# A change to a kernel

A Trainium2 kernel in raw Bass. Each change is traced through the code before it is run; then its result is given, and at the end why.

## The inputs

From the reference program:

~~~python
kernel_name = 'mk_xattn_ffn_d1_seqx_r4_f78b94'
~~~

The reference program's inputs, by name, type and shape:

~~~text
x: float32 [4, 512, 256]
ctx_1024: float32 [4, 1024, 256]
mask_BxS2_ik0: int32 [4, 1024]
L0_xattn_w_q: float32 [256, 256]
L0_xattn_w_k: float32 [256, 256]
L0_xattn_w_v: float32 [256, 256]
L0_xattn_w_o: float32 [256, 256]
L0_ffn_ln1_weight: float32 [256]
L0_ffn_ln1_bias: float32 [256]
L0_ffn_ln2_weight: float32 [256]
L0_ffn_ln2_bias: float32 [256]
L0_ffn_qkv_weight: float32 [384, 256]
L0_ffn_proj_weight: float32 [256, 256]
L0_ffn_router_weight: float32 [8, 256]
L0_ffn_moe_w1: float32 [8, 256, 512]
L0_ffn_moe_w2: float32 [8, 512, 256]
~~~

## The kernel

This version passes the check below. Parts that the changes do not touch are left out, as marked.

~~~python
import numpy as np
import collections
import concourse.bass as bass
from concourse import mybir
from contextlib import ExitStack
F32 = mybir.dt.float32
F32R = mybir.dt.float32r
BF16 = mybir.dt.bfloat16
I32 = mybir.dt.int32
U32 = mybir.dt.uint32
ALU = mybir.AluOpType
ACT = mybir.ActivationFunctionType
AX = mybir.AxisListType
P = 128
B, SQ, SK, D = 4, 512, 1024, 256
H, DK = 16, 16
KC = D // P
QT, KT = SQ // P, SK // P
NT = B * QT
# ... lines 20 to 32 left out
def attention_order():
    def maxes(quad):
        return [("max", quad, hp, qt, kh) for hp in range(2) for qt in range(QT) for kh in range(2)] + [("nm", quad), ("mxt", quad)]
    before = [("rate", 0), ("xn", 0), ("w", "q"), ("c", 0, 1), ("w", "k"), ("xT", 0), ("k", 0, 1, 0), ("k", 0, 1, 1), ("rope", 0, 1), ("c", 0, 0),
# ... lines 37 to 58 left out
    def place(time):
# ... lines 60 to 62 left out
        first, last = when(max(8 * (quad - 1) - LEAD, 0)), when(8 * quad - LEAD)
# ... lines 64 to 78 left out
    after = [("moments", 0), ("out", QUADS - 1), ("oT", B - 1), ("oP", B - 1, 0), ("oP", B - 1, 1)]
    order = before + [j for now in steps for what, j in now if what in ("job", "finish")] + after
    index = {j: n for n, j in enumerate(order)}
    assert len(index) == len(timed) + len(before) + len(after)
    for b in range(1, B):
        assert index[("xT", b)] < index[("out", 4 * (b - 1))]
        assert b < 2 or index[("oT", b - 2)] < index[("xn", b)] and index[("oP", b - 2, 1)] < index[("xT", b)]
        assert index[("q", b, 1)] < index.get(("oT", b - 1), len(order))
        assert all(index[("v", b - 1, g, 1)] < index[("c", b, g)] for g in range(2))
    return order, index, before, steps, after
def cross_attention(nc, ctx, io, xt, wide, narrow, values, ident, mv1, split_dram):
    order, index, before, group_steps, after = attention_order()
    def sb(name, shape, dt=F32):
        return ctx.enter_context(nc.sbuf_tensor(name, shape, dt))
    def sem(name):
        return ctx.enter_context(nc.semaphore(name))
# ... lines 95 to 99 left out
    keep = [sb(f"keep{i}", [P, 512]) for i in range(2)]
    stats = sb("stats", [P, NT, 6])
# ... lines 102 to 104 left out
    rstd = sb("rstd", [P, NT])
# ... lines 106 to 125 left out
    ones = outT[0:2, :]
# ... lines 127 to 132 left out
    x_in = [sem(f"x_in{b}") for b in range(B)]
    w_in = {w: sem(f"w{w}_in") for w in "qkvo"}
    ident_in, mask_in = sem("ident_in"), sem("mask_in")
    tab_in = [sem(f"tab_in{i}") for i in range(2)]
    c_in, first_in, quad_in = sem("c_in"), sem("first_in"), sem("quad_in")
    ones_set, ones_in, mask_set = sem("ones_set"), sem("ones_in"), sem("mask_set")
    shut_out = [sem(f"shut_out{b}") for b in range(B)]
    keep_in = [sem(f"keep_in{i}") for i in range(2)]
    stack_in = [sem(f"stack_in{i}") for i in range(3)]
    split_in, split_out = [[sem(f"split_{n}{i}") for i in range(3)] for n in ("in", "out")]
    maxrow_in = [sem(f"maxrow_in{i}") for i in range(2)]
    turned_out = [sem(f"turned_out{i}") for i in range(3)]
    values_prepared = sem("values_prepared")
    var_set, std_set = sem("var_set"), sem("std_set")
    dve_step, pool_step = sem("dve_step"), sem("pool_step")
    pe_done, dve_done, act_done, pool_done = sem("pe_done"), sem("dve_done"), sem("act_done"), sem("pool_done")
    score_ready, exp_done, pv_done, outT_set = sem("score_ready"), sem("exp_done"), sem("pv_done"), sem("outT_set")
# ... lines 150 to 173 left out
    for now in group_steps:
# ... lines 175 to 178 left out
    def by_pe(j):
        return pe_done, pe_no[j]
    def by_act(j):
        return act_done, act_no[j]
# ... lines 183 to 195 left out
        return by_act(j) if in_ring(j) and not (j[0] in ("q", "k") and turned_by_dve(j)) else by_dve(j)
# ... lines 197 to 213 left out
    def kept(j):
# ... lines 215 to 354 left out
    def _(pool):
        steps = [0]
        def step(ins):
            steps[0] += 1
            ins.then_inc(pool_step, 1)
        def settle():
            pool.wait_ge(pool_step, steps[0])
# ... lines 362 to 371 left out
        for j in order:
# ... lines 373 to 384 left out
            else:
                b, part = j[1:]
# ... lines 387 to 397 left out
        def fetch(n):
            src, chunks, cols, _ = pieces[n]
# ... lines 400 to 420 left out
    def _(act):
        def load_weight(w):
            act.dma_start(wraw[w], io["w" + w].rearrange("(k p) n -> p k n", p=P)).then_inc(w_in[w], 16)
        load_weight("q")
        load_weight("k")
        act.dma_start(ident[:, :], io["ident"]).then_inc(ident_in, 16)
        for w in "vo":
            load_weight(w)
        def job(j):
            kind = j[0]
            if kind == "rate":
                tiles = slice(0, QT) if j[1] == 0 else slice(QT, NT)
# ... lines 433 to 436 left out
            if kind == "w":
                act.wait_ge(w_in[j[1]], 16)
                nc.scalar.activation(w_hi[j[1]][:, :, :], wraw[j[1]], ACT.Copy).then_inc(act_done, 1)
                return
            act.wait_ge(*by_pe(j))
            slot = slot_of(j)
            if kind in ("xT", "oT"):
# ... lines 444 to 446 left out
                dst, src = xT_hi[:, :, :], slot[:, :, :]
            elif kind in ("q", "k"):
                b, part, eo = (j[1], 2, j[2]) if kind == "q" else j[1:]
# ... lines 450 to 452 left out
                dst, src = turn_a[set_of(b, part)][:, eo, :], slot
            elif kind == "v":
# ... lines 455 to 460 left out
                dst, src = vaug[b % 2][:, kt:kt + 2, :, 0:DK], slot.rearrange("p (k h d) -> p k h d", k=2, h=H)
            else:
# ... lines 463 to 465 left out
                dst, src = mxp[:, :], slot[0:8, :]
            nc.scalar.activation(dst, src, ACT.Copy).then_inc(act_done, 1)
        def exponential(n):
# ... lines 469 to 471 left out
            nc.scalar.activation(probs[:, n % NP, :], narrow[ring_no["score", n] % 3][:, :], ACT.Exp, scale=DK ** -0.5).then_inc(exp_done, 1)
        def take_out(quad):
            act.wait_ge(pv_done, 8 * (quad + 1))
            if quad >= 1:
                act.wait_ge(*by_pe(("out", quad - 1)))
            nc.scalar.activation(outT[:, :], values[:, :], ACT.Copy).then_inc(outT_set, 1)
        for j in before:
            job(j)
        act.wait_ge(ones_in, 12 * 16)
        act.wait_ge(*sets_stored(("rope", 0, 2)))
        for w in ("v", "o"):
            act.wait_ge(*by_pool(("w", w)))
        for now in group_steps:
            for what, j in now:
                if what == "score":
                    exponential(j)
                elif what == "weigh" and j % 8 == 7:
                    take_out(j // 8)
                elif what in ("job", "finish"):
                    job(j)
        take_out(QUADS - 1)
        for j in after:
            job(j)
    @block.vector
    def _(dve):
        steps = [0]
        def step(ins):
            steps[0] += 1
            ins.then_inc(dve_step, 1)
        def settle():
            dve.wait_ge(dve_step, steps[0])
# ... lines 503 to 520 left out
        for j in order:
# ... lines 522 to 565 left out
            elif kind == "rope":
                b, part = j[1:]
# ... lines 568 to 617 left out
    def _(pe):
        pe.wait_ge(ident_in, 16)
        def product(out, left, right, part=None):
# ... lines 621 to 713 left out
        def score(n):
# ... lines 715 to 721 left out
            nc.tensor.matmul(narrow[ring_no["score", n] % 3][:, :], kst[u % 3][r:r + R_ALL, h, P * kt:P * kt + P],
                             qst[u % 3][r:r + R_ALL, h, :], start=True, stop=True).then_inc(score_ready, 1)
# ... lines 724 to 739 left out
        for now in group_steps:
# ... lines 741 to 754 left out
E_, F, EH = 8, 512, 4
FC = F // P
REP = H // EH
QKV = D + 2 * EH * DK
LEAST = -3.4028234663852886e38
# ... lines 760 to 770 stand in the diff
        needs[item] = [i for i in after if i[1] >= 0]
    for j in range(QT):
        add(("first", j), ("rates", 0), ("T", j - 1, KC - 1))
        add(("keep", j), ("rates", 0), ("res", j - 2), ("n2", j - 2), ("qkvout", j, B - 1))
        for k in range(KC):
            add(("T", j, k), ("first", j), ("Thi", j, 0) if k else ("Thi", j - 1, KC - 1))
            add(("Thi", j, k), ("T", j, k), ("qkv", j - 1, B - 1), ("Tlo", j - 1, k))
# ... lines 778 to 784 stand in the diff
            add(("qkvout", j, s), ("qkv", j, s), ("mix", j - 2, B - 1), ("v0", j - 2))
# ... lines 786 to 795 left out
        add(("shares", j), ("exps", j))
        add(("res", j), ("hadd", j, 1), ("hadd", j, 0))
# ... lines 798 to 810 stand in the diff
        ready = [i for i in needs if i not in ended and all(n in ended for n in needs[i])]
        def begin(i):
            return max([free[work[i[0]][0]]] + [ended[n] + 0.25 for n in needs[i]])
        item = min(ready, key=lambda i: (begin(i), i[1]))
        engine, cost = work[item[0]]
        free[engine] = ended[item] = begin(item) + cost
        order.append((begin_of(ended, item, cost), item))
# ... lines 818 to 824 stand in the diff
    def sb(name, shape, dt=F32):
        return ctx.enter_context(nc.sbuf_tensor(name, shape, dt))
# ... lines 827 to 837 stand in the diff
    stats = sb("stats2", [P, B, 6])
# ... lines 839 to 868 stand in the diff
    proj_bank = narrow[2]
    router_bank, rank_bank, total_bank = values[:, 0:B * E_], values[:, B * E_:2 * B * E_], values[:, 2 * B * E_:2 * B * E_ + E_]
    xv = xt[:, :, :].rearrange("p (s t) d -> p s t d", s=B)
# ... lines 872 to 884 stand in the diff
            if item[0] in kinds:
# ... lines 886 to 889 left out
    def by_pe(*item):
        return pe_done, pe_no[item]
    def by_act(*item):
        return act_done, act_no[item]
    def by_dve(*item):
        return dve_done, dve_no[item]
    def shared(j, s, a):
# ... lines 897 to 902 stand in the diff
    @block.sync
    def _(sp):
        def load_expert(e):
            for i, (hi, lo) in enumerate((w1, w2)):
                for n, dst in enumerate((hi, lo)):
                    sp.dma_start(dst[:, e, :, :].rearrange("p k n -> p (k n)").bitcast(F32), split_dram[("w1", "w2")[i]][e][n]).then_inc(expert_in, 16)
        sp.dma_start(lncol[:, :, :], io["lncol"]).then_inc(first_in, 16)
# ... lines 910 to 936 stand in the diff
    @block.gpsimd
    def _(pool):
        sum_rows = out.rearrange("(s t p) d -> t p s d", s=B, p=P)
        for item in order:
            if item[0] == "res":
                j = item[1]
                pool.wait_ge(*by_dve("hadd", j, 0))
                pool.wait_ge(*by_dve("hadd", j, 1))
                pool.wait_ge(x_out, 16 * QT)
                pool.dma_start(sum_rows[j], hs[j % 2][:, :, :], accum_op=ALU.add).then_inc(sum_out[j], 16)
# ... lines 947 to 957 stand in the diff
            kind = item[0]
            if kind == "root":
                j, r = item[1:]
                act.wait_ge(*by_dve(("moments", "again", "stats")[r], j))
                if r < 2:
                    nc.scalar.activation(std1[:, :, :], var1[:, :, :], ACT.Sqrt).then_inc(act_done, 1)
                else:
                    nc.scalar.activation(std[:, :], varc[:, :], ACT.Sqrt).then_inc(act_done, 1)
            elif kind == "first":
                j = item[1]
                act.wait_ge(*by_dve("rates", 0))
                if j > 0:
                    act.wait_ge(*by_pe("T", j - 1, KC - 1))
# ... lines 971 to 999 left out
            elif kind == "Ahi":
                j, c = item[1:]
                act.wait_ge(*by_pe("ao", j, B - 1))
                if j > 0:
                    act.wait_ge(*by_pe("proj", j - 1, B - 1))
                nc.scalar.activation(aT_hi[:, c, :], ao_banks[c], ACT.Copy).then_inc(act_done, 1)
            elif kind == "keep":
                j = item[1]
                if j > 1:
                    act.wait_ge(*by_act("n2", j - 2))
# ... lines 1010 to 1012 left out
                last.then_inc(act_done, 1)
# ... lines 1014 to 1031 stand in the diff
    @block.vector
    def _(dve):
        steps = [0]
        def step(ins):
            steps[0] += 1
            ins.then_inc(dve_step, 1)
        def settle():
            dve.wait_ge(dve_step, steps[0])
# ... lines 1040 to 1048 left out
        for item in order:
# ... lines 1050 to 1084 left out
            elif kind == "score":
                j, s = item[1:]
                part = prod[:, SLOT[s]:SLOT[s] + s + 1, :]
# ... lines 1088 to 1130 left out
            elif kind == "rn":
                j = item[1]
                dve.wait_ge(*by_act("root", j, 2))
                if j > 0:
                    dve.wait_ge(*by_act("n2", j - 1))
# ... lines 1136 to 1141 stand in the diff
                lv = router_bank.rearrange("p (s e) -> p s e", e=E_)
                step(nc.vector.tensor_reduce(lmax[:, :], lv, axis=AX.X, op=ALU.max))
                settle()
                last = nc.vector.tensor_tensor(logits[:, :, :], lv, per_tile(lmax[:, :]), ALU.subtract)
            elif kind == "gates":
# ... lines 1147 to 1153 stand in the diff
                    step(nc.vector.max(best[:, s, :], logits[:, s, :]))
# ... lines 1155 to 1162 left out
            elif kind == "place":
# ... lines 1164 to 1167 left out
                dve.wait_ge(*by_pe("rank", j))
# ... lines 1169 to 1175 stand in the diff
                step(nc.vector.tensor_tensor(base[(j + 1) % 2][:, :], base[j % 2][:, :], total_bank, ALU.add))
                settle()
# ... lines 1178 to 1184 stand in the diff
        step(nc.vector.tensor_copy(tiles_i[:, :], tiles_f[:, :]))
        settle()
        step(nc.vector.tensor_scalar(tiles_i[:, :], tiles_i[:, :], 7, None, ALU.arith_shift_right))
# ... lines 1188 to 1210 stand in the diff
        def product(dst, hi, lo, cols, w_hi, w_lo):
# ... lines 1212 to 1215 left out
        def token_tile(s):
            return slice(P * s, P * s + P)
        for item in order:
# ... lines 1219 to 1221 left out
            j = item[1]
# ... lines 1223 to 1233 stand in the diff
                pe.wait_ge(small_in[0], 32)
                if (j, s) >= (0, 2):
                    pe.wait_ge(*by_act("qkvout", j - (s < 2), (s + 2) % B))
                last = product(qkv_banks[s % 2], yT_hi, yT_lo, token_tile(s), qkvw_hi, qkvw_lo)
            elif kind == "ao":
                s = item[2]
                pe.wait_ge(*(by_dve("mix", j, s) if s > 0 else by_act("v0", j)))
                if j > 0:
                    pe.wait_ge(*by_dve("Alo", j - 1, KC - 1))
# ... lines 1243 to 1245 left out
            elif kind == "proj":
# ... lines 1247 to 1249 left out
                if (j, s) >= (0, 2):
                    pe.wait_ge(*by_dve("hadd", j - (s < 2), 1 - s // 2))
                last = product(proj_bank[:, D * (s % 2):D * (s % 2) + D], aT_hi, aT_lo, token_tile(s), projw_hi, projw_lo)
            elif kind == "router":
                pe.wait_ge(*by_act("full2", j, KC - 1))
                pe.wait_ge(router_in, 16)
                if j > 0:
                    pe.wait_ge(*by_dve("place", j - 1))
                for s in range(B):
                    for k in range(KC):
                        last = nc.tensor.matmul(router_bank[:, E_ * s:E_ * s + E_], full2[:, k, token_tile(s)], router[:, k, :], start=k == 0, stop=k == KC - 1)
# ... lines 1261 to 1284 stand in the diff
    hT_hi, hT_lo = ([sb(f"h_{n}{i}", [P, FC, P], F32R) for i in range(2)] for n in ("hi", "lo"))
    res = [sb(f"res{i}", [P, D]) for i in range(SLOTS)]
    y_banks = [wide[0][:, i, 0:D].rearrange("p (k t) -> p k t", k=KC) for i in range(2)]
# ... lines 1288 to 1331 stand in the diff
            act.wait_ge(y_turned, n + 1)
# ... lines 1333 to 1355 left out
                split_y(n + 1)
# ... lines 1357 to 1362 stand in the diff
        def split_h(n):
            dve.wait_ge(h_hi_set, n + 1)
# ... lines 1365 to 1379 stand in the diff
        weigh(TILES - 1)
# ... lines 1381 to 1387 stand in the diff
                last = nc.tensor.transpose(y_banks[n % 2][:, k, :], y[n % SLOTS][:, P * k:P * k + P], ident[:, :])
            last.then_inc(y_turned, 1)
# ... lines 1390 to 1417 left out
        experts = {0: load(0)}
# ... lines 1419 to 1427 left out
def tables():
# ... lines 1429 to 1431 left out
    turn = np.stack([c, s], axis=1).reshape(P, 2, 2, 512).transpose(0, 2, 1, 3)
# ... lines 1433 to 1445 stand in the diff
        wide = [ctx.enter_context(nc.psum_tensor(f"wide{i}", [P, 2, 512], F32)) for i in range(2)]
        narrow = [ctx.enter_context(nc.psum_tensor(f"narrow{i}", [P, 512], F32)) for i in range(3)]
        values = ctx.enter_context(nc.psum_tensor("values", [P, 512], F32))
        ident = ctx.enter_context(nc.sbuf_tensor("ident", [P, P], F32))
        mv1 = ctx.enter_context(nc.sbuf_tensor("mv1", [P, QT, B, 2], F32))
# ... lines 1451 to 1468 stand in the diff
    a = {k: np.asarray(v) for k, v in inputs.items()}
    T = np.ascontiguousarray
    arrays = {
# ... lines 1472 to 1481 left out
        "lncol": T(np.stack([a["L0_ffn_ln1_weight"], a["L0_ffn_ln1_bias"], a["L0_ffn_ln2_weight"],
# ... lines 1483 to 1489 stand in the diff
    r = _run(nc, [{"in_" + n: v for n, v in arrays.items()}], core_ids=[0])
    return r.results[0]["out"].reshape(B, SQ, D)
~~~

## The check

Each version is built for the chip and then run in the instruction-level simulator with its race detector on. The run must end, and the outputs must be finite and agree with the reference within bounds. A version can fail by a data race, a semaphore race, a deadlock, NaN or inf, wrong values, a read of memory that it has not written, or a refusal by the build. The simulator fills memory that was never written with NaN and refuses most reads of bytes that still belong to an earlier tile.

## Change 1, to the kernel above

~~~diff
--- before.py
+++ after.py
@@ -760,11 +760,13 @@
 TOKENS = B * SQ
 TILES = 2 * TOKENS // P + E_ - 1
 ROWS = (E_ - 1) * TOKENS + TILES * P
+WIDE = D + 2
+FAR = 1 << 24
 def second_block_order():
     work = {"moments": ("DVE", 2.2), "root": ("ACT", 0.3), "again": ("DVE", 0.8), "rates": ("DVE", 0.8), "first": ("ACT", 2.1), "T": ("PE", 0.7), "Thi": ("ACT", 1.3), "Tlo": ("DVE", 0.7),
             "qkv": ("PE", 1.3), "qkvout": ("ACT", 0.5), "score": ("DVE", 2.0), "top": ("DVE", 0.9), "exps": ("ACT", 0.6), "shares": ("DVE", 1.4), "v0": ("ACT", 0.4), "mix": ("DVE", 1.2),
             "ao": ("PE", 1.6), "Ahi": ("ACT", 0.6), "Alo": ("DVE", 0.7), "keep": ("ACT", 2.1), "proj": ("PE", 1.0), "hadd": ("DVE", 0.7), "res": ("POOL", 1.0),
-            "stats": ("DVE", 2.1), "rn": ("DVE", 0.4), "n2": ("ACT", 2.1), "T2": ("PE", 0.7), "full2": ("ACT", 0.7), "router": ("PE", 1.3), "lsub": ("DVE", 0.5),
+            "stats": ("DVE", 2.1), "rn": ("DVE", 0.4), "n2": ("ACT", 2.1), "twin": ("DVE", 0.8), "T2": ("PE", 0.7), "full2": ("ACT", 0.7), "router": ("PE", 1.3), "lsub": ("DVE", 0.5),
             "rexp": ("ACT", 0.4), "gates": ("DVE", 2.0), "rank": ("PE", 0.8), "place": ("DVE", 1.5), "scatter": ("POOL", 8.5)}
     needs = {("moments", 0): [], ("root", 0, 0): [("moments", 0)], ("again", 0): [("root", 0, 0)], ("root", 0, 1): [("again", 0)], ("rates", 0): [("root", 0, 1)]}
     def add(item, *after):
@@ -778,7 +780,7 @@
             add(("Tlo", j, k), ("Thi", j, k))
             add(("Ahi", j, k), ("ao", j, B - 1), ("proj", j - 1, B - 1))
             add(("Alo", j, k), ("Ahi", j, k))
-            add(("T2", j, k), ("n2", j), ("full2", j, 0) if k else ("full2", j - 1, KC - 1))
+            add(("T2", j, k), ("n2", j), (("Thi", j, 1) if j == QT - 1 else ("full2", j, 0)) if k else ("full2", j - 1, KC - 1))
             add(("full2", j, k), ("T2", j, k), ("router", j - 1))
         for s in range(B):
             add(("qkv", j, s), ("Tlo", j, KC - 1), ("qkvout", j - (s < 2), (s + 2) % B))
@@ -798,13 +800,14 @@
         add(("stats", j), ("hadd", j, 1), ("hadd", j, 0), ("rn", j - 1))
         add(("root", j, 2), ("stats", j))
         add(("rn", j), ("root", j, 2), ("n2", j - 1))
-        add(("n2", j), ("rn", j), ("T2", j - 1, KC - 1))
+        add(("n2", j), ("rn", j), ("scatter", j - 2))
+        add(("twin", j), ("n2", j))
         add(("router", j), ("full2", j, 0), ("full2", j, KC - 1), ("lsub", j - 1), ("place", j - 1))
         add(("lsub", j), ("router", j), ("place", j - 1))
         add(("rexp", j), ("lsub", j))
         add(("gates", j), ("rexp", j))
         add(("rank", j), ("gates", j))
-        add(("place", j), ("rank", j))
+        add(("place", j), ("rank", j), ("twin", j))
         add(("scatter", j), ("place", j), ("scatter", j - 1))
     free, ended, order = collections.Counter(), {}, []
     while len(ended) < len(needs):
@@ -818,7 +821,7 @@
     return [item for _, item in sorted(order, key=lambda x: x[0])]
 def begin_of(ended, item, cost):
     return ended[item] - cost
-def second_block(nc, ctx, io, xt, wide, narrow, values, w1, w2, split_dram, ident, lncol, mv1, y_dram, meta_dram, out, table):
+def second_block(nc, ctx, io, xt, wide, narrow, values, w1, w2, split_dram, ident, lncol, mv1, list_dram, out, table, keep, far):
     order = second_block_order()
     index = {item: n for n, item in enumerate(order)}
     (w1_hi, w1_lo), (w2_hi, w2_lo) = w1, w2
@@ -827,11 +830,13 @@
     def sem(name):
         return ctx.enter_context(nc.semaphore(name))
     router = sb("router", [P, KC, E_])
-    qkvw_hi, qkvw_lo = sb("qkvw_hi", [P, KC, QKV], F32R), sb("qkvw_lo", [P, KC, QKV], F32R)
-    projw_hi, projw_lo = sb("projw_hi", [P, KC, D], F32R), sb("projw_lo", [P, KC, D], F32R)
-    below, every = sb("below", [P, P]), sb("every", [P, 1])
+    qkvw_hi = w2_hi[:, E_ - 1, :, :].rearrange("p f d -> p (f d)")[:, 0:KC * QKV].rearrange("p (k n) -> p k n", k=KC)
+    qkvw_lo = w2_lo[:, E_ - 1, :, :].rearrange("p f d -> p (f d)")[:, 0:KC * QKV].rearrange("p (k n) -> p k n", k=KC)
+    projw_hi, projw_lo = w2_hi[:, E_ - 2, 0:KC, :], w2_lo[:, E_ - 2, 0:KC, :]
+    below, every = sb("below", [P, P], BF16), sb("every", [P, P], BF16)
     iota = sb("iota", [P, E_])
-    steps39, upto = sb("steps39", [1, TILES]), sb("upto", [1, E_, E_])
+    steps39, upto = sb("steps39", [P, TILES]), sb("upto", [P, E_, E_])
+    lane = sb("lane", [P, 1])
     var1, std1 = sb("var1", [P, QT, B]), sb("std1", [P, QT, B])
     rate1, rate2 = sb("rate1", [P, QT, B]), sb("rate2", [P, QT, B])
     shift1, shift2 = sb("shift1", [P, QT, B]), sb("shift2", [P, QT, B])
@@ -839,30 +844,31 @@
     mv = sb("mv2", [P, B, 2])
     varc, std, rstd, shift = (sb(n, [P, B]) for n in ("varc2", "std2", "rstd2", "shift2c"))
     hs = [sb(f"h{i}", [P, B, D]) for i in range(2)]
-    norm, n2 = sb("norm", [P, B, D]), sb("n2", [P, B, D])
+    norm = sb("norm", [P, B, D])
+    lists = [sb(f"lists{i}", [P, 2, B, WIDE]) for i in range(2)]
     full, full2 = sb("full", [P, KC, 512]), sb("full2", [P, KC, 512])
     yT_hi, yT_lo = w1_hi[:, E_ - 2, :, :], w1_lo[:, E_ - 2, :, :]
     aT_hi, aT_lo = w1_hi[:, E_ - 1, :, :], w1_lo[:, E_ - 1, :, :]
     qkvs = [sb(f"qkv{i}", [P, B, QKV]) for i in range(2)]
     SLOT = (0, 1, 3, 6)
     prod = sb("prod", [P, 10, D])
-    stats1 = n2[:, 0, 0:QT * 6].rearrange("p (t n) -> p t n", n=6)
+    stats1 = norm[:, 0, 0:QT * 6].rearrange("p (t n) -> p t n", n=6)
     sc, share = sb("sc", [P, B, B, H]), sb("share", [P, B - 1, B, H])
     top, den = sb("top", [P, B - 1, H]), sb("den", [P, B - 1, H])
     logits = sb("logits", [P, B, E_])
     lmax, gsum = sb("lmax", [P, B]), sb("gsum", [P, B])
     best = sb("best", [P, B, 8])
     which = sb("which", [P, B, 8], U32)
-    chosen, both = sb("chosen", [P, 2, B, E_]), sb("both", [P, B, E_])
+    chosen, both = sb("chosen", [P, 2, B, E_]), sb("both", [P, B, E_], BF16)
     base = [sb(f"base{i}", [P, E_]) for i in range(2)]
     pos, posf = sb("pos", [P, B, E_]), sb("posf", [P, 2, B])
     rows_to = sb("rows_to", [P, QT, 2, B], U32)
-    meta = sb("meta", [P, QT, 2, B, 2], U32)
-    many = sb("many", [1, E_])
-    tiles_i, tiles_f, ends = sb("tiles_i", [1, E_], I32), sb("tiles_f", [1, E_]), sb("ends", [1, E_])
-    before = prod[0:1, 0:2, :].rearrange("p s d -> p (s d)")[:, 0:TILES * (E_ - 1)].rearrange("p (n e) -> p n e", e=E_ - 1)
-    stride = sb("stride", [1, E_ - 1])
-    found = prod[0:1, 3, 0:2 * TILES].rearrange("p (r n) -> p r n", r=2)
+    tokid = sb("tokid", [P, QT, 2, B], U32)
+    many = sb("many", [P, E_])
+    tiles_i, tiles_f, ends = sb("tiles_i", [P, E_], I32), sb("tiles_f", [P, E_]), sb("ends", [P, E_])
+    before, farther, shorter = (prod[:, i:i + 2, :].rearrange("p s d -> p (s d)")[:, 0:TILES * (E_ - 1)].rearrange("p (n e) -> p n e", e=E_ - 1) for i in (0, 2, 4))
+    stride, fewer = sb("stride", [P, E_ - 1]), sb("fewer", [P, E_ - 1])
+    found, past = prod[:, 6, 0:2 * TILES].rearrange("p (r n) -> p r n", r=2), prod[:, 7, 0:TILES]
     T_bank, T2_bank = narrow[0:2]
     qkv_banks = [wide[0][:, i, 0:QKV] for i in range(2)]
     ao_banks = [wide[1][:, i, :] for i in range(2)]
@@ -872,13 +878,13 @@
     pe_done, act_done, dve_done = sem("pe_done2"), sem("act_done2"), sem("dve_done2")
     dve_step = sem("dve_step2")
     first_in, const_in, router_in, small_in = sem("lncol_in"), sem("const_in2"), sem("router_in"), [sem("wqkv_in"), sem("wproj_in")]
-    expert_in, y_out, x_out, pad_out = sem("expert_in"), sem("y_out"), sem("x_out"), sem("pad_out")
+    expert_in, x_out = sem("expert_in"), sem("x_out")
     sum_out = [sem(f"sum_out{j}") for j in range(QT)]
     scattered = [sem(f"scattered{j}") for j in range(QT)]
     table_set = sem("table_set")
     ON_PE = ("T", "qkv", "ao", "proj", "T2", "router", "rank")
     ON_ACT = ("root", "first", "Thi", "qkvout", "exps", "v0", "Ahi", "keep", "n2", "full2", "rexp")
-    ON_DVE = ("moments", "again", "rates", "Tlo", "score", "top", "shares", "mix", "Alo", "hadd", "stats", "rn", "lsub", "gates", "place")
+    ON_DVE = ("moments", "again", "rates", "Tlo", "score", "top", "shares", "mix", "Alo", "hadd", "stats", "rn", "lsub", "gates", "place", "twin")
     def counted(kinds):
         n, out = 0, {}
         for item in order:
@@ -897,6 +903,8 @@
         return qkvs[j % 2][:, s, a:a + EH * DK].rearrange("p (g r d) -> p g r d", g=EH, r=1).to_broadcast([P, EH, REP, DK])
     def value(j, s):
         return shared(j, s, D + EH * DK)
+    def turned_bank(j, k):
+        return T_bank if (j, k) == (QT - 1, 1) else T2_bank
     def by_group(a):
         return a.rearrange("p (g r d) -> p g r d", g=EH, r=REP)
     block = ctx.enter_context(nc.Block())
@@ -910,27 +918,20 @@
         for i, (name, hi, lo) in enumerate((("wqkv", qkvw_hi, qkvw_lo), ("wproj", projw_hi, projw_lo))):
             for n, dst in enumerate((hi, lo)):
                 sp.dma_start(dst[:, :, :].rearrange("p k n -> p (k n)").bitcast(F32), split_dram[name][n]).then_inc(small_in[i], 16)
-        for tile, name in ((iota, "iota"), (base[0], "region"), (below, "below"), (every, "every"), (steps39, "steps39")):
+        for tile, name in ((iota, "iota"), (base[0], "region"), (below.bitcast(mybir.dt.uint16), "below"), (every.bitcast(mybir.dt.uint16), "every"), (steps39, "steps39"), (lane, "lane")):
             sp.dma_start(tile[:, :], io[name]).then_inc(const_in, 16)
-        sp.dma_start(meta[:, :, :, :, :], io["metaid"]).then_inc(const_in, 16)
+        sp.dma_start(tokid[:, :, :, :], io["tokid"]).then_inc(const_in, 16)
         sp.dma_start(upto[:, :, :], io["upto"]).then_inc(const_in, 16)
         sp.dma_start(router[:, :, :], io["router"].rearrange("(k p) n -> p k n", p=P)).then_inc(router_in, 16)
         sum_rows = out.rearrange("(s t p) d -> t p s d", s=B, p=P)
-        y_rows = y_dram.rearrange("(s t p) d -> t p s d", s=B, p=P)
         for j in range(QT):
             sp.dma_start(sum_rows[j], xv[:, :, j, :]).then_inc(x_out, 16)
-        sp.dma_start(meta_dram.rearrange("(a b) c -> a (b c)", b=P), io["padrows"].rearrange("(a b) c -> a (b c)", b=P)).then_inc(pad_out, 16)
         for e in range(E_ - 2):
             load_expert(e)
-        for j in range(QT):
-            if j == QT - 1:
-                sp.wait_ge(*by_pe("proj", j, B - 1))
-                for e in range(E_ - 2, E_):
-                    load_expert(e)
-            sp.wait_ge(*by_act("n2", j))
-            sp.dma_start(y_rows[j], n2[:, :, :]).then_inc(y_out, 16)
+        sp.wait_ge(*by_pe("proj", QT - 1, B - 1))
+        for e in range(E_ - 2, E_):
+            load_expert(e)
         sp.wait_ge(expert_in, 64 * E_)
-        sp.wait_ge(y_out, 16 * QT)
         for j in range(QT):
             sp.wait_ge(sum_out[j], 16)
             sp.wait_ge(scattered[j], 16 * 8)
@@ -947,11 +948,10 @@
             elif item[0] == "scatter":
                 j = item[1]
                 pool.wait_ge(*by_dve("place", j))
-                pool.wait_ge(pad_out, 16)
                 for i in range(2):
                     for s in range(B):
-                        pool.indirect_dma_start(meta_dram, bass.IndirectOffsetOnAxis(rows_to[:, j, i, s:s + 1], 0),
-                                                meta[:, j, i, s, :], None).then_inc(scattered[j], 16)
+                        pool.indirect_dma_start(list_dram, bass.IndirectOffsetOnAxis(rows_to[:, j, i, s:s + 1], 0),
+                                                lists[j % 2][:, i, s, :].bitcast(U32), None).then_inc(scattered[j], 16)
     @block.scalar
     def _(act):
         for item in order:
@@ -1014,18 +1014,18 @@
             elif kind == "n2":
                 j = item[1]
                 act.wait_ge(*by_dve("rn", j))
-                if j > 0:
-                    act.wait_ge(*by_pe("T2", j - 1, KC - 1))
-                    act.wait_ge(y_out, 16 * j)
+                if j > 1:
+                    act.wait_ge(*by_pe("T2", j - 2, KC - 1))
+                    act.wait_ge(scattered[j - 2], 16 * 8)
                 for s in range(B):
-                    last = nc.scalar.activation(n2[:, s, :], hs[j % 2][:, s, :], ACT.Identity, scale=rstd[:, s:s + 1], bias=shift[:, s:s + 1])
+                    last = nc.scalar.activation(lists[j % 2][:, 0, s, 0:D], hs[j % 2][:, s, :], ACT.Identity, scale=rstd[:, s:s + 1], bias=shift[:, s:s + 1])
                 last.then_inc(act_done, 1)
             elif kind == "full2":
                 j, k = item[1:]
                 act.wait_ge(*by_pe("T2", j, k))
                 if j > 0:
                     act.wait_ge(*by_pe("router", j - 1))
-                nc.scalar.activation(full2[:, k, :], T2_bank[:, :], ACT.Identity, scale=lncol[:, 2, k:k + 1], bias=lncol[:, 3, k:k + 1]).then_inc(act_done, 1)
+                nc.scalar.activation(full2[:, k, :], turned_bank(j, k)[:, :], ACT.Identity, scale=lncol[:, 2, k:k + 1], bias=lncol[:, 3, k:k + 1]).then_inc(act_done, 1)
             elif kind == "rexp":
                 act.wait_ge(*by_dve("lsub", item[1]))
                 nc.scalar.activation(logits[:, :, :], logits[:, :, :], ACT.Exp).then_inc(act_done, 1)
@@ -1136,6 +1136,15 @@
                 step(nc.vector.reciprocal(rstd[:, :], std[:, :]))
                 settle()
                 last = nc.vector.scalar_tensor_tensor(out=shift[:, :], in0=mv[:, :, 0], scalar=-1.0, in1=rstd[:, :], op0=ALU.mult, op1=ALU.mult)
+            elif kind == "twin":
+                j = item[1]
+                dve.wait_ge(*by_act("n2", j))
+                if j == 0:
+                    dve.wait_ge(const_in, 16 * 8)
+                if j > 1:
+                    dve.wait_ge(scattered[j - 2], 16 * 8)
+                step(nc.vector.tensor_copy(lists[j % 2][:, :, :, D].bitcast(U32), tokid[:, j, :, :]))
+                last = nc.vector.tensor_copy(lists[j % 2][:, 1, :, 0:D], lists[j % 2][:, 0, :, 0:D])
             elif kind == "lsub":
                 j = item[1]
                 dve.wait_ge(*by_pe("router", j))
@@ -1147,7 +1156,7 @@
                 j = item[1]
                 dve.wait_ge(*by_act("rexp", j))
                 if j == 0:
-                    dve.wait_ge(const_in, 16 * 7)
+                    dve.wait_ge(const_in, 16 * 8)
                 else:
                     dve.wait_ge(*by_pe("rank", j - 1))
                 for s in range(B):
@@ -1169,7 +1178,7 @@
                 step(nc.vector.tensor_tensor(pos[:, :, :], rank_bank.rearrange("p (s e) -> p s e", e=E_), over_tiles(base[j % 2][:, :]), ALU.add))
                 settle()
                 step(nc.vector.tensor_tensor(chosen[:, :, :, :], chosen[:, :, :, :], pos[:, :, :].unsqueeze(1).to_broadcast([P, 2, B, E_]), ALU.mult))
-                step(nc.vector.tensor_tensor(meta[:, j, :, :, 1].bitcast(F32), best[:, :, 0:2].rearrange("p s i -> p i s"),
+                step(nc.vector.tensor_tensor(lists[j % 2][:, :, :, D + 1], best[:, :, 0:2].rearrange("p s i -> p i s"),
                                              lmax[:, :].unsqueeze(1).to_broadcast([P, 2, B]), ALU.mult))
                 settle()
                 step(nc.vector.tensor_reduce(posf[:, :, :], chosen[:, :, :, :], axis=AX.X, op=ALU.add))
@@ -1178,7 +1187,7 @@
                 last = nc.vector.tensor_copy(rows_to[:, j, :, :], posf[:, :, :])
             last.then_inc(dve_done, 1)
         dve.wait_ge(dve_done, own)
-        step(nc.vector.scalar_tensor_tensor(out=many[:, :], in0=iota[0:1, :], scalar=-1.0 * TOKENS, in1=base[QT % 2][0:1, :], op0=ALU.mult, op1=ALU.add))
+        step(nc.vector.scalar_tensor_tensor(out=many[:, :], in0=iota[:, :], scalar=-1.0 * TOKENS, in1=base[QT % 2][:, :], op0=ALU.mult, op1=ALU.add))
         settle()
         step(nc.vector.tensor_scalar_add(tiles_f[:, :], many[:, :], P - 1.0))
         settle()
@@ -1188,23 +1197,33 @@
         settle()
         step(nc.vector.tensor_copy(tiles_f[:, :], tiles_i[:, :]))
         settle()
-        step(nc.vector.tensor_tensor(upto[:, :, :], upto[:, :, :], tiles_f[:, :].unsqueeze(1).to_broadcast([1, E_, E_]), ALU.mult))
+        step(nc.vector.tensor_tensor(upto[:, :, :], upto[:, :, :], tiles_f[:, :].unsqueeze(1).to_broadcast([P, E_, E_]), ALU.mult))
         settle()
         step(nc.vector.tensor_reduce(ends[:, :], upto[:, :, :], axis=AX.X, op=ALU.add))
+        step(nc.vector.tensor_tensor(fewer[:, :], many[:, 0:E_ - 1], many[:, 1:E_], ALU.subtract))
         step(nc.vector.tensor_scalar(stride[:, :], tiles_f[:, 0:E_ - 1], -1.0 * P, 1.0 * TOKENS, ALU.mult, ALU.add))
         settle()
-        step(nc.vector.tensor_tensor(before[:, :, :], steps39[:, :].unsqueeze(2).to_broadcast([1, TILES, E_ - 1]),
-                                     ends[:, 0:E_ - 1].unsqueeze(1).to_broadcast([1, TILES, E_ - 1]), ALU.is_ge))
-        settle()
+        step(nc.vector.tensor_tensor(before[:, :, :], steps39[:, :].unsqueeze(2).to_broadcast([P, TILES, E_ - 1]),
+                                     ends[:, 0:E_ - 1].unsqueeze(1).to_broadcast([P, TILES, E_ - 1]), ALU.is_ge))
+        step(nc.vector.scalar_tensor_tensor(out=fewer[:, :], in0=tiles_f[:, 0:E_ - 1], scalar=-1.0 * P, in1=fewer[:, :], op0=ALU.mult, op1=ALU.add))
+        settle()
+        step(nc.vector.tensor_tensor(farther[:, :, :], before[:, :, :], stride[:, :].unsqueeze(1).to_broadcast([P, TILES, E_ - 1]), ALU.mult))
+        step(nc.vector.tensor_tensor(shorter[:, :, :], before[:, :, :], fewer[:, :].unsqueeze(1).to_broadcast([P, TILES, E_ - 1]), ALU.mult))
         step(nc.vector.tensor_reduce(found[:, 0, :], before[:, :, :], axis=AX.X, op=ALU.add))
         settle()
-        step(nc.vector.tensor_tensor(before[:, :, :], before[:, :, :], stride[:, :].unsqueeze(1).to_broadcast([1, TILES, E_ - 1]), ALU.mult))
-        settle()
-        step(nc.vector.tensor_reduce(found[:, 1, :], before[:, :, :], axis=AX.X, op=ALU.add))
+        step(nc.vector.tensor_reduce(found[:, 1, :], farther[:, :, :], axis=AX.X, op=ALU.add))
+        step(nc.vector.tensor_reduce(past[:, :], shorter[:, :, :], axis=AX.X, op=ALU.add))
         settle()
         step(nc.vector.scalar_tensor_tensor(out=found[:, 1, :], in0=steps39[:, :], scalar=1.0 * P, in1=found[:, 1, :], op0=ALU.mult, op1=ALU.add))
-        settle()
-        nc.vector.tensor_copy(table[:, :, :], found[:, :, :]).then_inc(table_set, 1)
+        step(nc.vector.scalar_tensor_tensor(out=past[:, :], in0=steps39[:, :], scalar=1.0 * P, in1=past[:, :], op0=ALU.mult, op1=ALU.add))
+        step(nc.vector.tensor_tensor(lane[:, :], lane[:, :], many[:, 0:1], ALU.subtract))
+        settle()
+        nc.vector.tensor_copy(table[:, :, :], found[0:1, :, :]).then_inc(table_set, 1)
+        step(nc.vector.tensor_scalar(past[:, :], past[:, :], lane[:, 0:1], None, ALU.add))
+        settle()
+        step(nc.vector.tensor_scalar(keep[:, :], past[:, :], 0.0, -1.0, ALU.is_lt, ALU.mult))
+        step(nc.vector.tensor_scalar(far[:, :], past[:, :], 0.0, 1.0 * FAR, ALU.is_ge, ALU.mult))
+        settle()
         dve.wait_ge(table_set, 1)
     @block.tensor
     def _(pe):
@@ -1223,11 +1242,14 @@
             if kind in ("T", "T2"):
                 k = item[2]
                 pe.wait_ge(*by_act("first" if kind == "T" else "n2", j))
-                if (j, k) > (0, 0):
+                bank = T_bank if kind == "T" else turned_bank(j, k)
+                if kind == "T2" and (j, k) == (QT - 1, 1):
+                    pe.wait_ge(*by_act("Thi", j, 1))
+                elif (j, k) > (0, 0):
                     pe.wait_ge(*by_act("Thi" if kind == "T" else "full2", j - (k == 0), KC - 1 if k == 0 else 0))
-                src = norm if kind == "T" else n2
                 for s in range(B):
-                    last = nc.tensor.transpose((T_bank if kind == "T" else T2_bank)[:, token_tile(s)], src[:, s, P * k:P * k + P], ident[:, :])
+                    src = norm[:, s, :] if kind == "T" else lists[j % 2][:, 0, s, 0:D]
+                    last = nc.tensor.transpose(bank[:, token_tile(s)], src[:, P * k:P * k + P], ident[:, :])
             elif kind == "qkv":
                 s = item[2]
                 pe.wait_ge(*by_dve("Tlo", j, KC - 1))
@@ -1261,24 +1283,22 @@
             else:
                 pe.wait_ge(*by_dve("gates", j))
                 chosen_by = both[:, :, :].rearrange("p s e -> p (s e)")
-                ones = every[:, :].to_broadcast([P, P])
+                ones = every[:, :]
                 nc.tensor.matmul(rank_bank, below[:, :], chosen_by, start=True, stop=False)
                 for d in range(1, B):
                     nc.tensor.matmul(rank_bank[:, E_ * d:], ones, chosen_by[:, 0:E_ * (B - d)], start=False, stop=d == B - 1)
                 for s in range(B):
                     last = nc.tensor.matmul(total_bank, ones, both[:, s, :], start=s == 0, stop=s == B - 1)
             last.then_inc(pe_done, 1)
-AHEAD = 4
 SLOTS = 6
-LISTS = 12
-def experts_block(nc, ctx, wide, narrow, values, w1, w2, ident, lncol, y_dram, meta_dram, out, table):
+def experts_block(nc, ctx, wide, narrow, values, w1, w2, ident, lncol, list_dram, out, table, keep, far):
     (w1_hi, w1_lo), (w2_hi, w2_lo) = w1, w2
     def sb(name, shape, dt=F32):
         return ctx.enter_context(nc.sbuf_tensor(name, shape, dt))
     def sem(name):
         return ctx.enter_context(nc.semaphore(name))
-    row = [sb(f"row{i}", [P, 2], U32) for i in range(LISTS)]
-    y = [sb(f"y{i}", [P, D]) for i in range(SLOTS)]
+    y = [sb(f"y{i}", [P, WIDE]) for i in range(SLOTS)]
+    token = [sb(f"token{i}", [P, 1], U32) for i in range(SLOTS)]
     yT = [sb(f"y_full{i}", [P, KC, P]) for i in range(2)]
     yT_hi, yT_lo = ([sb(f"y_{n}{i}", [P, KC, P], F32R) for i in range(2)] for n in ("hi", "lo"))
     act_out = [sb(f"gelu{i}", [P, F]) for i in range(2)]
@@ -1288,44 +1308,27 @@
     up_banks = [wide[1][:, i, :] for i in range(2)]
     h_banks = [narrow[i][:, :].rearrange("p (f t) -> p f t", f=FC) for i in range(2)]
     down_banks = [narrow[2][:, 0:D], values[:, 0:D]]
-    blank = sem("blank")
-    row_in = [sem(f"row_in{i}") for i in range(LISTS)]
     y_in = [sem(f"y_in{i}") for i in range(SLOTS)]
     y_turned, up_done, h_turned, down_done = sem("y_turned"), sem("up_done"), sem("h_turned"), sem("down_done")
     y_hi_set, y_lo_set, gelu_set, h_hi_set, h_lo_set, res_set = (sem(n) for n in ("y_hi_set", "y_lo_set", "gelu_set", "h_hi_set", "h_lo_set", "res_set"))
-    added = sem("added")
+    added, kept, token_set = sem("added"), sem("kept"), sem("token_set")
     block = ctx.enter_context(nc.Block())
     @block.sync
     def _(sp):
         for n in range(TILES):
             start = sp.value_load(table[0:1, 1, n:n + 1], min_val=0, max_val=ROWS - P)
-            if n >= LISTS:
-                sp.wait_ge(added, 16 * (n - LISTS + 1))
-            sp.dma_start(row[n % LISTS][:, :], meta_dram[bass.ds(start, P), :]).then_inc(row_in[n % LISTS], 16)
+            if n >= SLOTS:
+                sp.wait_ge(res_set, n - SLOTS + 1)
+            sp.dma_start(y[n % SLOTS][:, :].bitcast(U32), list_dram[bass.ds(start, P), :]).then_inc(y_in[n % SLOTS], 16)
         sp.wait_ge(added, 16 * TILES)
     @block.gpsimd
     def _(pool):
-        for i in range(SLOTS):
-            nc.gpsimd.memset(y[i][:, :], 0.0).then_inc(blank, 1)
-        pool.wait_ge(blank, SLOTS)
-        def gather(n):
-            pool.wait_ge(row_in[n % LISTS], 16 * (n // LISTS + 1))
-            if n >= SLOTS:
-                pool.wait_ge(y_turned, n - SLOTS + 1)
-            pool.indirect_dma_start(y[n % SLOTS][:, :], None, y_dram, bass.IndirectOffsetOnAxis(row[n % LISTS][:, 0:1], 0),
-                                    bounds_check=TOKENS - 1, oob_is_err=False).then_inc(y_in[n % SLOTS], 16)
-        def add(n):
+        for n in range(TILES):
             pool.wait_ge(res_set, n + 1)
             if n > 0:
                 pool.wait_ge(added, 16 * n)
-            pool.indirect_dma_start(out, bass.IndirectOffsetOnAxis(row[n % LISTS][:, 0:1], 0), res[n % SLOTS][:, :], None,
+            pool.indirect_dma_start(out, bass.IndirectOffsetOnAxis(token[n % SLOTS][:, 0:1], 0), res[n % SLOTS][:, :], None,
                                     bounds_check=TOKENS - 1, oob_is_err=False, compute_op=ALU.add).then_inc(added, 16)
-        for n in range(AHEAD):
-            gather(n)
-        for n in range(TILES):
-            if n + AHEAD < TILES:
-                gather(n + AHEAD)
-            add(n)
     @block.scalar
     def _(act):
         def split_y(n):
@@ -1357,6 +1360,13 @@
         split_h(TILES - 1)
     @block.vector
     def _(dve):
+        def mask(n):
+            dve.wait_ge(y_in[n % SLOTS], 16 * (n // SLOTS + 1))
+            nc.vector.tensor_tensor(y[n % SLOTS][:, :].bitcast(I32), y[n % SLOTS][:, :].bitcast(I32), keep[:, n:n + 1].to_broadcast([P, WIDE]), ALU.bitwise_and).then_inc(kept, 1)
+            if n >= SLOTS:
+                dve.wait_ge(added, 16 * (n - SLOTS + 1))
+            dve.wait_ge(kept, n + 1)
+            nc.vector.tensor_tensor(token[n % SLOTS][:, :], y[n % SLOTS][:, D:D + 1].bitcast(U32), far[:, n:n + 1], ALU.bitwise_or).then_inc(token_set, 1)
         def split_y(n):
             dve.wait_ge(y_hi_set, n + 1)
             nc.vector.tensor_tensor(yT_lo[n % 2][:, :, :], yT[n % 2][:, :, :], yT_hi[n % 2][:, :, :].bitcast(F32), ALU.subtract).then_inc(y_lo_set, 1)
@@ -1365,15 +1375,20 @@
             nc.vector.tensor_tensor(hT_lo[n % 2][:, :, :], h_banks[n % 2], hT_hi[n % 2][:, :, :].bitcast(F32), ALU.subtract).then_inc(h_lo_set, 1)
         def weigh(n):
             dve.wait_ge(down_done, n + 1)
+            dve.wait_ge(token_set, n + 1)
             if n >= SLOTS:
                 dve.wait_ge(added, 16 * (n - SLOTS + 1))
-            nc.vector.tensor_scalar(res[n % SLOTS][:, :], down_banks[n % 2], row[n % LISTS][:, 1:2].bitcast(F32), None, ALU.mult).then_inc(res_set, 1)
+            nc.vector.tensor_scalar(res[n % SLOTS][:, :], down_banks[n % 2], y[n % SLOTS][:, D + 1:D + 2], None, ALU.mult).then_inc(res_set, 1)
+        mask(0)
+        mask(1)
         split_y(0)
         for n in range(TILES):
             if n > 0:
                 split_h(n - 1)
             if n + 1 < TILES:
                 split_y(n + 1)
+            if n + 2 < TILES:
+                mask(n + 2)
             if n > 0:
                 weigh(n - 1)
         split_h(TILES - 1)
@@ -1381,7 +1396,7 @@
     @block.tensor
     def _(pe):
         def turn_y(n):
-            pe.wait_ge(y_in[n % SLOTS], 16 * (n // SLOTS + 1))
+            pe.wait_ge(kept, n + 1)
             if n >= 2:
                 pe.wait_ge(y_lo_set, n - 1)
             for k in range(KC):
@@ -1433,13 +1448,12 @@
     rows = np.arange(P, dtype=np.float32)
     experts = np.arange(E_, dtype=np.float32)
     token = np.arange(P)[:, None, None] + P * np.arange(QT)[None, :, None] + SQ * np.arange(B)[None, None, :]
-    meta = np.zeros((P, QT, 2, B, 2), dtype=np.uint32)
-    meta[:, :, :, :, 0] = token[:, :, None, :]
-    unused = np.stack([np.full(ROWS, TOKENS), np.zeros(ROWS, dtype=np.int64)], axis=1)
+    tokid = np.broadcast_to(token[:, :, None, :], (P, QT, 2, B)).astype(np.uint32)
+    one = np.uint16(0x3F80)
     return {"tab": np.ascontiguousarray(turn), "ident": np.eye(P, dtype=np.float32), "iota": np.tile(experts, (P, 1)),
-            "region": np.tile(TOKENS * experts, (P, 1)), "below": (rows[:, None] < rows[None, :]).astype(np.float32),
-            "every": np.ones((P, 1), dtype=np.float32), "metaid": meta, "steps39": np.arange(TILES, dtype=np.float32)[None, :],
-            "upto": (experts[None, :, None] >= experts[None, None, :]).astype(np.float32), "padrows": unused.astype(np.uint32)}
+            "region": np.tile(TOKENS * experts, (P, 1)), "below": np.where(rows[:, None] < rows[None, :], one, np.uint16(0)),
+            "every": np.full((P, P), one), "tokid": np.ascontiguousarray(tokid), "steps39": np.tile(np.arange(TILES, dtype=np.float32), (P, 1)), "lane": rows[:, None],
+            "upto": np.tile((experts[None, :, None] >= experts[None, None, :]).astype(np.float32), (P, 1, 1))}
 def program(nc, io, out):
     with ExitStack() as ctx:
         xt = ctx.enter_context(nc.sbuf_tensor("xt", [P, NT, D], F32))
@@ -1451,18 +1465,19 @@
         split_dram = {n: [nc.dram_tensor(f"{n}_{half}", [P, size], F32, kind="Internal").ap() for half in ("hi", "lo")] for n, size in (("wqkv", KC * QKV), ("wproj", KC * D))}
         for n in ("w1", "w2"):
             split_dram[n] = [[nc.dram_tensor(f"{n}_{half}{e}", [P, KC * F], F32, kind="Internal").ap() for half in ("hi", "lo")] for e in range(E_)]
-        y_dram = nc.dram_tensor("y_rows", [TOKENS, D], F32, kind="Internal").ap()
-        meta_dram = nc.dram_tensor("meta_rows", [ROWS, 2], U32, kind="Internal").ap()
+        list_dram = nc.dram_tensor("list_rows", [ROWS, WIDE], U32, kind="Internal").ap()
         with ExitStack() as part:
             cross_attention(nc, part, io, xt, wide, narrow, values, ident, mv1, split_dram)
         w1 = [ctx.enter_context(nc.sbuf_tensor(f"w1_{n}", [P, E_, KC, F], F32R)) for n in ("hi", "lo")]
         w2 = [ctx.enter_context(nc.sbuf_tensor(f"w2_{n}", [P, E_, FC, D], F32R)) for n in ("hi", "lo")]
         table = ctx.enter_context(nc.sbuf_tensor("table", [1, 2, TILES], I32))
+        keep = ctx.enter_context(nc.sbuf_tensor("keep", [P, TILES], I32))
+        far = ctx.enter_context(nc.sbuf_tensor("far", [P, TILES], U32))
         lncol = ctx.enter_context(nc.sbuf_tensor("lncol", [P, 4, KC], F32))
         with ExitStack() as part:
-            second_block(nc, part, io, xt, wide, narrow, values, w1, w2, split_dram, ident, lncol, mv1, y_dram, meta_dram, out, table)
+            second_block(nc, part, io, xt, wide, narrow, values, w1, w2, split_dram, ident, lncol, mv1, list_dram, out, table, keep, far)
         with ExitStack() as part:
-            experts_block(nc, part, wide, narrow, values, w1, w2, ident, lncol, y_dram, meta_dram, out, table)
+            experts_block(nc, part, wide, narrow, values, w1, w2, ident, lncol, list_dram, out, table, keep, far)
 def kernel(**inputs):
     import concourse.bacc as _bacc
     from concourse.bass_utils import run_bass_kernel_spmd as _run
@@ -1483,7 +1498,7 @@
                              a["L0_ffn_ln2_bias"]]).reshape(4, KC, P).transpose(2, 0, 1)),
         **tables(),
     }
-    nc = _bacc.Bacc("TRN2", target_bir_lowering=False, num_devices=1)
+    nc = _bacc.Bacc("TRN2", target_bir_lowering=False, num_devices=1, dynamic_dma_scratch_size=8192)
     io = {n: nc.dram_tensor("in_" + n, v.shape, mybir.dt.from_np(v.dtype), kind="ExternalInput").ap() for n, v in arrays.items()}
     out = nc.dram_tensor("out", (B * SQ, D), F32, kind="ExternalOutput").ap()
     program(nc, io, out)
~~~

### Trace

1. Hunks in order.
- Constants: `WIDE = 258`, `FAR = 1 << 24`. The schedule gets `twin` on DVE, T2(3,1) depends on Thi(3,1), n2(j) on scatter(j-2), place(j) on twin(j).
- Signature: `y_dram` and `meta_dram` give way to `list_dram`, `keep`, `far`.
- Buffers: qkvw and projw alias w2 of experts 7 and 6. `below`, `every` and `both` become BF16. The one-row tables grow to P rows. `n2` becomes `lists[2]`, and `stats1` moves into `norm`.
- Semaphores: `y_out` and `pad_out` go.
- `turned_bank`: T2(3,1) uses narrow[0].
- SP loads: `tokid`, `lane`; pad and y stores removed.
- Pool scatters 258-word rows.
- ACT n2 and full2, DVE twin, gates, place and tail, PE T2 and rank are rewritten.
- Experts: no gather; SP loads `y`, DVE masks and forms `token`.
- Host tables, allocations and `dynamic_dma_scratch_size=8192`.

2. Schedule. Is there a cycle? n2(j) needs scatter(j-2) → place(j-2) → rank(j-2) → router(j-2), all of index j-2. T2(3,1) needs Thi(3,1), which precedes qkv(3,·) and so n2(3). The list is sorted by begin times that respect every dependency with positive costs, so each engine's queue follows one topological order. The new code waits (T2(j-2,1), scattered[j-2], n2, Thi) are all covered by those edges. No cycle.

3. Aliased weights. One expert of w2 holds FC*D = 1024 elements; KC*QKV = 2*384 = 768 fit. projw takes 2*256 = 512. Can experts 6 and 7 overwrite them early? `sp.wait_ge(*by_pe("proj", QT - 1, B - 1))` stands before `load_expert(6)`. proj(3,3) follows all qkv through ao, and the skill's TensorE page states that matmuls complete in program order. yT and aT in w1 rest on the same wait. Experts 0..5 touch other indices.

4. `stats1` in `norm`: 24 floats. The first writer of `norm` should be first(0), which has `act.wait_ge(*by_dve("rates", 0))`, after the moments. The line that fills `stats1` is left out; its name ties it to the moments.

5. Constants. Six tiles in the loop (iota, region, below, every, steps39, lane), then tokid and upto: 8 transfers, 128. Both `const_in` waits ask 16*8, the full count. PE reads `below` after gates(0), which waited. The uint16 table 0x3F80 is BF16 1.0. Both matmul operands are BF16; 0 and 1 are exact and sums stay in fp32 PSUM. The line writing `both` is left out; a plain elementwise sum of two 0/1 masks would be exact. `below.bitcast(...)` is called on the tensor itself; no printed line decides whether that is offered.

6. `lists` life. j=0 and 1 use slots 0 and 1 without waiting. j=2: ACT waits T2(0,1) and `scattered[0]` ≥ 128, which is 2*4 = 8 DMAs of 16, then writes slot 0. twin(2) waits n2(2) and scattered[0] also, then writes columns D and half 1. place(2) writes column D+1 after twin on DVE. Can Pool scatter before twin's token copy lands? That copy increments only `dve_step`, but place runs `settle()` on the whole `dve_step` count before its last instruction, and Pool waits for place. The large copy increments `dve_done`, which the place count includes. twin reads columns 0:D while writing other bytes. Column D is written through a U32 view from U32; ids below 2048 are exact.

7. T banks. T(3,1) is the last T; does anyone still read narrow[0] when T2(3,1) writes it? The passing T(j,1) reuses the bank on Thi(j,0) alone, so only Thi is its reader as far as the waits show, and T2(3,1) waits `by_act("Thi", j, 1)`. full2(3,1) reads `turned_bank(3,1)`, the same bank. T2(3,0) still waits full2(2,1). Consistent.

8. Tail arithmetic. TILES = 39, so `before` needs 39*7 = 273 of 512 elements; the views sit at prod 0:2, 2:4, 4:6, with `found` in 6 (78 of 256) and `past` in 7. For tile n of expert e, `fewer` telescopes: many_0 - many_e - 128*(tiles before e). Adding 128n, lane and -many_0 gives 128*(n - tiles before e) + lane - many_e, the row's distance past the count. Below 0 means a real row. `keep` is -1 or (minus) 0, so all ones or zero in I32; `far` is 0 or 2^24, exact.

9. Tail ordering. Is a result read one instruction too soon? `fewer` is written, settled with `stride`, rewritten next to `before` (disjoint), settled; `farther` and `shorter` settle before their reductions; `past` and `lane` settle before their sum; the sum settles before `keep` and `far`; those settle before the block ends. The table copy reads `found`, which nothing later writes. No gap.

10. Unwritten DRAM rows. The pad fill is gone, so the tail of an expert's last tile reads list rows nobody wrote, possibly NaN bits. SP moves them as U32 on both sides. The first engine operation on them is `bitwise_and` in I32 with `keep` zero; the skill's page on DVE operands says raw bits pass exactly in that mode. PE waits `kept` ≥ n+1 and so sees 0.0. The weight column becomes 0 and token 0|2^24, above `TOKENS - 1`, and is dropped. Whether the simulator objects to the raw copy itself is not decided by a printed line; a NaN fill alone does no harm. Start rows reach at most 38*128 + 7*2048 = ROWS - P, within bounds.

11. Expert ring. Load 6 waits `res_set` ≥ 1, so weigh(0) is done; weigh(0) waited token_set ≥ 1 and down_done ≥ 1, covering the token read and the transposes. In iteration n=4, mask(6) wants y_in[0] ≥ 32 and `added` ≥ 16; weigh(0) ran in iteration 1, so both come. Middle n=20: mask(22) wants 17 adds; weighs 0..18 have run. Last mask is 38 at n=36, wanting 33 adds with 35 weighs done. No deadlock. In mask, `dve.wait_ge(kept, n + 1)` guards the same-engine read. Pool reads token[n] after res_set ≥ n+1, itself after token_set ≥ n+1; token is rewritten only after that add is complete.

12. Space in the second block, bytes per partition. Outer: xt 16384, ident 512, mv1 128, weights 131072, table 312, keep and far 312, lncol 32: 148752. Inner: constants with router and lane 1024; rates and statistics 576; hs 8192, norm 4096, lists 2*8256 = 16512, full pair 8192, qkvs 12288, prod 10240; sc, share, top, den 2176; the remaining small ones 1400: 64696. Total 213448. With 16 KiB scratch the room is about 212,800, short by about 600; with 8192 it is about 221,000, leaving about 7,600. It fits because of the scratch change. Does the halved ring suffice? The largest printed Pool DMA is the residual sum, 512 rows of 1 KiB, about 33 write descriptors per engine; cross-attention's Pool fetches are left out.

13. Weighing. Riskiest access: the load of never-written list rows, closed by `keep` and `bitwise_and` before any float use. Remaining doubts are the simulator's view of that raw read, the BF16 write of `both`, the bitcast on a tensor and the smaller scratch. No printed line leads to a failure; the forecast is a pass.

Verdict before the run: it passes the check (chance of passing: 82 in 100).

### Result

The version read memory that it had not written, or went out of bounds.

~~~text
RuntimeError: Attempt to read data for DRAM tensor list_rows accessed memory that's partially uninitialized
~~~

## Trying a fix

The message names `list_rows`: a read met bytes partly unwritten. Pool's scatters write just 2 * TOKENS = 4096 of ROWS = 7 * 2048 + 39 * 128 = 19328 rows. In the experts block SP loads 128 whole rows per tile, all 39 tiles, so partly filled and unused tiles include rows no scatter named. `keep` masks only after that DMA. Removing the `padrows` store and its `pad_out` wait set it off; step 10 left this raw copy undecided. A repair must write all 19328 rows before the first scatter, since the counts are known only at run time. Masking clears the filler, so `xt`, already read unwaited by the `sum_rows` stores, can supply it without a host table. `y` and `token` are wholly written, so neither repeats the slip.

~~~diff
--- before.py
+++ after.py
@@ -879,5 +879,7 @@
     dve_step = sem("dve_step2")
     first_in, const_in, router_in, small_in = sem("lncol_in"), sem("const_in2"), sem("router_in"), [sem("wqkv_in"), sem("wproj_in")]
-    expert_in, x_out = sem("expert_in"), sem("x_out")
+    expert_in, x_out, pad_out = sem("expert_in"), sem("x_out"), sem("pad_out")
+    pad_rows = NT * D // WIDE
+    pads = range(0, ROWS // P, pad_rows)
     sum_out = [sem(f"sum_out{j}") for j in range(QT)]
     scattered = [sem(f"scattered{j}") for j in range(QT)]
@@ -927,4 +929,8 @@
         for j in range(QT):
             sp.dma_start(sum_rows[j], xv[:, :, j, :]).then_inc(x_out, 16)
+        filler = xt[:, :, :].rearrange("p n d -> p (n d)")
+        for a in pads:
+            m = min(pad_rows, ROWS // P - a)
+            sp.dma_start(list_dram[P * a:P * (a + m), :].rearrange("(p r) c -> p (r c)", p=P), filler[:, 0:m * WIDE].bitcast(U32)).then_inc(pad_out, 16)
         for e in range(E_ - 2):
             load_expert(e)
@@ -949,4 +955,5 @@
                 j = item[1]
                 pool.wait_ge(*by_dve("place", j))
+                pool.wait_ge(pad_out, 16 * len(pads))
                 for i in range(2):
                     for s in range(B):
~~~

ROWS // P is 151; pieces of 15 rows per partition give ten full DMAs and one of a single row, so eleven completions make 176 and every row is written. Each piece needs at most 3870 of the 4096 words in `xt`. Pool waits for 176 before any scatter, so filler cannot land over a list row. No SBUF is added. The remaining risks are a left-out write to `xt` and a later fault this one hid; a pass is likely. Chance of passing: 85 in 100.

The patched version passed the check.

The run confirms that initialising `list_dram` clears the refusal and that no second fault shows; the patched version was not run on a chip. It quiets the check: filler and stale bytes are masked alike. Pool's first scatter now waits for eleven extra stores. "A repair must write all 19328 rows" is too strong: the first row of regions 0 to 6 is loaded only where a scatter wrote it. A zero table could replace `xt`.

## Why change 1 failed

The deciding rule comes from the check's statement: a read of memory that the version has not written can fail it, here even as a raw copy. Before the change, the `padrows` store initialised every row of `meta_dram`, and Pool's wait on `pad_out` put it before the scatters. The loads cover distinct rows, 39 × 128 = 4992, so at least 896 have no writer whatever the routing.

On a chip (not run), `bitwise_and` with zero clears such a row, raw bits being exact in that mode by the Trainium skill's DVE operand page. `far` then puts the token at 2^24, past `TOKENS - 1`, so the add is dropped.

The trace in hindsight. Step 10 reached the exact place: "The pad fill is gone, so the tail of an expert's last tile reads list rows nobody wrote". It then traced only the harm to values, and left the raw copy open as "not decided by a printed line". The check's own text decides it: it lists "a read of memory that it has not written" as a failure separate from NaN, and makes no exception for a DMA or for bytes masked later. Comparing the rows loaded with the rows scattered would have made the fault certain on every input. The step also named only last-tile tails and omitted the wholly unused tiles.

Step 13 ranked this access as riskiest and called it closed by `keep` and `bitwise_and`, which act only after the refused read. Its "No printed line leads to a failure" was false: the printed load and the deleted `padrows` store lead to this one. The byte sums in step 12, the ring counts in step 11 and the upper bound in step 10 hold on a recount, and the patched version passed with all three unchanged.

To carry over. When a DRAM buffer is loaded, and above all when a change removes the store that initialised it, check that every row loaded has been written before the load. A count of rows can prove that a writer is missing, but equal counts do not prove that none is. Under this check a later mask does not excuse the load of an unwritten row, even where it makes the values harmless.
